# A change to a kernel

A Trainium2 kernel in Tile. Each change is traced through the code before it is run; then its result is given, and at the end why.

## The kernel

This version passes the check below. Parts that the changes do not touch are left out, as marked.

~~~python
from contextlib import ExitStack
import concourse.bass as bass
import concourse.tile as tile
from concourse import mybir
from concourse.bass import ds, ts
from concourse.masks import make_identity
from concourse._compat import with_exitstack
F32 = mybir.dt.float32
I32 = mybir.dt.int32
AF = mybir.ActivationFunctionType
ALU = mybir.AluOpType
AX = mybir.AxisListType
P = 128
EPS = 1e-5
NBIG = 32
RECIPROCALS_MIN, RECIPROCALS_MAX = 1e-20, 1e20
PARAMS = ["gn_w0", "gn_b0", "bq0", "bk0", "bv0", "bp0", "gn_w1", "gn_b1", "bq1", "bk1", "bv1", "bp1"]
@with_exitstack
def two_attention_blocks_kernel(
    ctx: ExitStack,
    tc: tile.TileContext,
    x: bass.AP,
# ... lines 23 to 26 left out
):
    nc = tc.nc
    B, C, T = x.shape
    KC = C // P
    HT = T // 2
    NS = T // P
    const = ctx.enter_context(tc.tile_pool(name="const", bufs=1))
    small = ctx.enter_context(tc.tile_pool(name="small", bufs=3))
    par = const.tile([P, 4 * len(PARAMS)], F32, name="par")
    nc.scalar.dma_start(par, params)
    gm = const.tile([P, 2, P], F32, name="gm")
    nc.scalar.dma_start(gm, gmat.rearrange("l p m -> p l m"))
    ident = const.tile([P, P], F32, name="ident")
    make_identity(nc, ident)
    ones = const.tile([P, P], F32, name="ones")
    nc.vector.memset(ones, 1.0)
    mhalf = const.tile([P, KC], F32, name="mhalf")
    nc.vector.memset(mhalf, -0.5)
    low_recs = const.tile([P, 2, P], F32, name="low_recs")
    nc.vector.memset(low_recs, 1.0)
    all_recs = const.tile([P, 2, P], F32, name="all_recs")
    nc.gpsimd.memset(all_recs, 0.0)
    def matmul(*args, **kw):
        tc.keep_in_program_order(nc.tensor.matmul(*args, **kw))
    def transpose(*args):
        tc.keep_in_program_order(nc.tensor.transpose(*args))
    def pcols(name):
        i = 4 * PARAMS.index(name)
        return par[:, i : i + 4]
    def pcol(name, c):
        return pcols(name)[:, c : c + 1]
    ubias = const.tile([P, KC], F32, name="ubias")
    obias = [const.tile([P, KC], F32, name=f"obias{i}") for i in range(2)]
    dram = ctx.enter_context(tc.tile_pool(name="dram", bufs=1, space=bass.MemoryType.DRAM))
    products = {n: dram.tile([C, C], F32, name=f"product_{n}") for n in "mz"}
    weights = {"q": w[0], "k": w[1], "v": w[2], "p": w[3], **products}
    class GroupNorm:
        def __init__(self, layer, uid):
            self.layer, self.uid = layer, uid
            self.mv = small.tile([P, KC, 2], F32, tag="mv", name=f"mv_{uid}")
            self.st = [None] * KC
        def half_stats(self, c, half, xh):
            if self.st[c] is None:
                self.st[c] = small.tile([P, 2, 6], F32, tag="bnst", bufs=4, name=f"bnst_{self.uid}_{c}")
            nc.vector.bn_stats(self.st[c][:, half, :], xh)
        def end_stats(self, c):
            nc.vector.bn_aggr(self.mv[:, c, :], self.st[c])
        def stats(self, c, xt):
            for i in range(2):
                self.half_stats(c, i, xt[:, ts(i, HT)])
            self.end_stats(c)
        def group_mean(self, ps):
            mean, var = self.mv[:, :, 0], self.mv[:, :, 1]
            matmul(ps, gm[:, self.layer, :], mean, start=True, stop=True)
            self.gmean = small.tile([P, KC], F32, tag="gmean", name=f"gmean_{self.uid}")
            nc.vector.tensor_copy(self.gmean, ps)
            d = small.tile([P, KC], F32, tag="d", name=f"d_{self.uid}")
            nc.vector.tensor_sub(d, mean, self.gmean)
            d2 = small.tile([P, KC], F32, tag="d2", name=f"d2_{self.uid}")
            nc.vector.tensor_mul(d2, d, d)
            self.dv = small.tile([P, KC], F32, tag="dv", name=f"dv_{self.uid}")
            nc.vector.tensor_add(self.dv, d2, var)
        def affine(self, ps):
            matmul(ps, gm[:, self.layer, :], self.dv, start=True, stop=True)
            ve = small.tile([P, KC], F32, tag="ve", name=f"ve_{self.uid}")
            nc.vector.tensor_scalar(ve, ps, EPS, None, ALU.add)
            rstd = small.tile([P, KC], F32, tag="rstd", name=f"rstd_{self.uid}")
            nc.gpsimd.tensor_tensor(rstd, ve, mhalf, ALU.pow)
            self.s = small.tile([P, KC], F32, tag="s", name=f"s_{self.uid}")
            nc.vector.tensor_mul(self.s, rstd, pcols(f"gn_w{self.layer}"))
            ms = small.tile([P, KC], F32, tag="ms", name=f"ms_{self.uid}")
            nc.vector.tensor_mul(ms, self.gmean, self.s)
            self.b = small.tile([P, KC], F32, tag="b", name=f"b_{self.uid}")
            nc.vector.tensor_sub(self.b, pcols(f"gn_b{self.layer}"), ms)
        def apply(self, engine, dst, src, c):
            s, b = self.s[:, c : c + 1], self.b[:, c : c + 1]
            if engine is nc.scalar:
                nc.scalar.activation(dst, src, AF.Identity, bias=b, scale=s)
            else:
                engine.tensor_scalar(dst, src, s, b, ALU.mult, ALU.add)
    def left_sums(lo, hi, s124, add, sub):
        n = len(lo)
        s1, s2, s4 = ([f(j) for j in range(n)] for f in s124)
        a11, a21, a12, a22 = [l[0] for l in lo], [l[1] for l in lo], [h[0] for h in hi], [h[1] for h in hi]
        steps = [lambda j=j: add(s1[j], a21[j], a22[j]) for j in range(n)]
        steps += [lambda j=j: sub(s2[j], s1[j], a11[j]) for j in range(n)]
        steps += [lambda j=j: sub(a21[j], a11[j], a21[j]) for j in range(n)]
        steps += [lambda j=j: sub(s4[j], a12[j], s2[j]) for j in range(n)]
        return {1: a11, 2: a12, 3: s4, 4: a22, 5: s1, 6: s2, 7: a21}, steps
    def right_sums(lo, hi, t124, sub):
        n = len(lo)
        t1, t2, t4 = ([f(j) for j in range(n)] for f in t124)
        b11, b12, b21, b22 = [l[0] for l in lo], [l[1] for l in lo], [h[0] for h in hi], [h[1] for h in hi]
        steps = [lambda j=j: sub(t1[j], b12[j], b11[j]) for j in range(n)]
        steps += [lambda j=j: sub(t2[j], b22[j], t1[j]) for j in range(n)]
        steps += [lambda j=j: sub(b12[j], b22[j], b12[j]) for j in range(n)]
        steps += [lambda j=j: sub(t4[j], b21[j], t2[j]) for j in range(n)]
        return {1: b11, 2: b21, 3: b22, 4: t4, 5: t1, 6: t2, 7: b12}, steps
    def main_path(ctx):
        big = ctx.enter_context(tc.tile_pool(name="big", bufs=NBIG))
        wpool = ctx.enter_context(tc.tile_pool(name="wpool", bufs=3))
        upool = ctx.enter_context(tc.tile_pool(name="upool", bufs=1))
        rpool = ctx.enter_context(tc.tile_pool(name="rpool", bufs=2))
        rowpool = ctx.enter_context(tc.tile_pool(name="rows", bufs=3, space=bass.MemoryType.DRAM))
        spool = ctx.enter_context(tc.tile_pool(name="spill", bufs=2, space=bass.MemoryType.DRAM))
        ps_acc = ctx.enter_context(tc.tile_pool(name="ps_acc", bufs=2, space=bass.MemoryType.PSUM))
        def big_tile(name, shape=(P, T)):
            return big.tile(list(shape), F32, tag="big", name=name)
        def pair_tile(name):
            return big_tile(name, (P, 2, HT))
        def acc_tile(name):
            return ps_acc.tile([P, HT], F32, tag="acc", name=name)
        ps_pools = []
        ps_stack = ctx.enter_context(ExitStack())
        def psum_pools(stage, bufs):
            finish()
            ps_stack.close()
            ps_pools[:] = [
                ps_stack.enter_context(
                    tc.tile_pool(name=f"ps_{stage}_{n}", bufs=bufs, space=bass.MemoryType.PSUM)
                ) for n in "abc"
            ]
        def load_x(b, c, what):
            t = big_tile(f"{what}_{b}_{c}")
            nc.sync.dma_start(t, x[b, c * P : (c + 1) * P, :])
            return t
        background = []
        def run_background(n):
            for _ in range(min(n, len(background))):
                background.pop(0)()
        tail = []
        def finish():
            while tail:
                tail.pop(0)()
        def wino(uid, mm, done, middle=(6, 2, 5, 7), hooks=(), after=(), back=2):
            hooks = list(hooks)
            ps, t1, u2, u3 = {}, {}, {}, {}
            bank = {1: "a", 2: "a", 6: "b", 7: "b", 4: "b", 5: "c", 3: "c"}
            def u_tile(what, i):
                return upool.tile([P, HT], F32, tag=f"{what}{i}", bufs=2 if what == "t" else 1, name=f"{what}{i}_{uid}")
            def upper(t, i, what):
                t[i] = u_tile(what, i)
                nc.vector.tensor_add(t[i], ps["b", i], t1[i])
            def step(p):
                n = bank[p]
                for i in range(2):
                    start = (n, i) not in ps
                    if start:
                        ps[n, i] = ps_pools["abc".index(n)].tile([P, HT], F32, tag="ps", name=f"ps{n}{i}_{uid}")
                    mm(p, i, ps[n, i], start)
                    if p == 1:
                        t1[i] = u_tile("t", i)
                        nc.scalar.copy(t1[i], ps["a", i])
                    elif p == 2:
                        done(i, 0, 0, ps["a", i], None)
                    elif p == 6:
                        upper(u2, i, "u")
                    elif p == 7:
                        upper(u3, i, "w")
                        done(i, 1, 1, ps["c", i], u3[i])
                    elif p == 4:
                        done(i, 1, 0, ps["b", i], t1[i])
                    elif p == 3:
                        done(i, 0, 1, ps["c", i], u2[i])
                run_background(back)
                for f in hooks.pop(0) if hooks else ():
                    f()
            step(1)
            finish()
            for p in middle:
                step(p)
            tail.extend([lambda: step(4), lambda: step(3), *after])
        wdram = {n: dram.tile([P, 7, 2, C // 2], F32, name=f"sums_{n}") for n in weights}
        def weight_factors(t):
            return {p: t[:, p - 1, :, :] for p in range(1, 8)}
        def prepare(n):
            t = wpool.tile([P, 7, 2, C // 2], F32, tag="w", name=f"prepare_{n}")
            half = lambda kh, mh: weights[n][ts(kh, C // 2), ts(mh, C // 2)].rearrange("(k p) m -> p k m", p=P)
            f = weight_factors(t)
            for p, kh, mh in ((1, 0, 0), (7, 0, 1), (4, 1, 1), (2, 1, 0)):
                nc.sync.dma_start(f[p], half(kh, mh))
            _, steps = left_sums(
                [(f[1], f[7])], [(f[2], f[4])], (lambda j: f[5], lambda j: f[6], lambda j: f[3]),
                nc.vector.tensor_add, nc.vector.tensor_sub,
            )
            return t, steps
        def keep(n, t):
            nc.sync.dma_start(wdram[n], t)
        uses = []
        for b in range(B):
            uses += ["v", "p", "q", "k", "m", "z"] if b + 1 < B else ["p", "m", "z"]
        loaded = []
        def load_weight():
            if uses:
                n = uses.pop(0)
                t = wpool.tile([P, 7, 2, C // 2], F32, tag="w", name=f"w_{n}_{len(uses)}")
                nc.sync.dma_start(t, wdram[n])
                loaded.append((n, t))
        def weight(n):
            name, t = loaded.pop(0)
            assert name == n
            return weight_factors(t)
        def image_factors(h, uid):
            tiles = [pair_tile(f"t{i}_{uid}") for i in (1, 2, 4)]
            halves = lambda t: (t[:, :HT], t[:, HT:])
            return right_sums(
                [halves(t) for t in h[:2]], [halves(t) for t in h[2:]],
                [lambda j, t=t: t[:, j, :] for t in tiles], nc.vector.tensor_sub,
            )
        def by_channel(wf, hf, uid, done, **kw):
            def mm(p, i, ps, start):
                for k in range(2):
                    matmul(ps, wf[p][:, k, ts(i, P)], hf[p][k], start=start and k == 0, stop=k == 1, skip_group_check=True)
            wino(uid, mm, done, **kw)
        def by_token(wf, hf, name, **kw):
            out = [big_tile(f"{name}_{j}", (P, 2, C)) for j in range(NS // 2)]
            def mm(p, i, ps, start):
                for jj in range(2):
                    for k in range(2):
                        matmul(
                            ps[:, ts(jj, C // 2)], hf[p][k][:, ts(2 * i + jj, P)], wf[p][:, k, :],
                            start=start and (jj, k) == (0, 0), stop=(jj, k) == (1, 1), skip_group_check=True,
                        )
            def done(i, r, c, ps, u):
                dst = out[2 * c + i][:, :, ts(r, C // 2)]
                src = ps.rearrange("p (a b) -> p a b", a=2)
                if u is None:
                    nc.scalar.copy(dst, src)
                else:
                    nc.vector.tensor_add(dst, src, u.rearrange("p (a b) -> p a b", a=2))
            wino(name, mm, done, **kw)
            return out
        def biased(out, bias):
            def done(i, r, c, ps, u):
                oc = 2 * r + i
                dst = out[oc][:, ts(c, HT)]
                if u is None:
                    nc.scalar.activation(dst, ps, AF.Identity, bias=bias[:, oc : oc + 1])
                else:
                    nc.vector.scalar_tensor_tensor(dst, ps, bias[:, oc : oc + 1], u, ALU.add, ALU.add)
            return done
        def channel_tiles(name):
            return [big_tile(f"{name}_{c}") for c in range(KC)]
        def conv(wf, hf, bias, name, **kw):
            out = channel_tiles(name)
            by_channel(wf, hf, name, biased(out, bias), **kw)
            return out
        def reciprocals(total, uid, across):
            sums = acc_tile(f"sums_{uid}")[:, : 2 * P].rearrange("p (a b) -> p a b", a=2)
            for i in range(4):
                matmul(sums[ts(i, 32), :, :], ones[:, :32], total[:, :, ts(i, P)], start=True, stop=True)
            rc = rpool.tile([P, 2, P], F32, tag="rc", name=f"rc_{uid}")
            nc.vector.reciprocal(rc, sums)
            nc.vector.tensor_tensor(low_recs, low_recs, rc, ALU.min)
            nc.gpsimd.tensor_tensor(all_recs, all_recs, rc, ALU.add)
            rows = rowpool.tile([2, 4, P], F32, tag="rows", name=f"rows_{uid}")
            nc.sync.dma_start(rows.rearrange("j i n -> i j n"), rc[0:P:32, :, :])
            if across:
                r = pair_tile(f"r_{uid}")
                for j in range(2):
                    row = rows[j : j + 1].rearrange("j i n -> j (i n)")
                    nc.sync.dma_start(r[:, j, :], row.to_broadcast([P, HT]))
            else:
                r = rpool.tile([P, HT], F32, tag="r", name=f"r_{uid}")
                for j in range(2):
                    row = rows[j : j + 1].rearrange("j i n -> j (i n)")
                    nc.sync.dma_start(r[ts(j, 64), :], row.to_broadcast([64, HT]))
            return r
        def attention0(b, q, k, v, extra):
            a = channel_tiles(f"a0_{b}")
            scaled = None
            n = 0
            for hp in range(KC):
                for tb in range(2):
                    uid = f"0_{b}_{hp}_{tb}"
                    total = pair_tile(f"sum_{uid}")
                    es = []
                    for s in range(NS):
                        sc = ps_pools[n % 3].tile([P, 2, HT], F32, tag="sc", name=f"sc_{uid}_{s}")
                        n += 1
                        for j in range(2):
                            matmul(
                                sc[:, j, :], k[hp][ts(j, 64), ts(s, P)], q[hp][ts(j, 64), ts(tb, HT)],
                                start=True, stop=True,
                            )
                        e = pair_tile(f"e_{uid}_{s}")
                        nc.scalar.activation(e, sc, AF.Exp, scale=(C // 8) ** -0.5)
                        if s == 1:
                            nc.vector.tensor_add(total, es[0], e)
                        elif s > 1:
                            nc.vector.tensor_add(total, total, e)
                        es.append(e)
                    for f in extra.pop(0) if extra else ():
                        f()
                    if scaled:
                        scaled()
                    av = acc_tile(f"av_{uid}")
                    for s in range(NS):
                        for j in range(2):
                            matmul(
                                av[ts(j, 64), :], v[s // 2][:, s % 2, hp * P + j * 64 : hp * P + (j + 1) * 64],
                                es[s][:, j, :], start=(s == 0), stop=(s == NS - 1),
                            )
                    for f in extra.pop(0) if extra else ():
                        f()
                    r = reciprocals(total, uid, False)
                    def scaled(hp=hp, tb=tb, av=av, r=r):
                        nc.vector.tensor_mul(a[hp][:, ts(tb, HT)], av, r)
            assert not extra
            return a, scaled
        def scores1(b, gf, hf, uid):
            e = [big_tile(f"e_{uid}_{s}") for s in range(NS)]
            total = pair_tile(f"sum_{uid}")
            flat = total.rearrange("p a b -> p (a b)")
            scale = C**-0.5
            halves = lambda t: (t[:, :HT], t[:, HT:])
            ef = {p: [] for p in range(1, 8)}
            def part(j):
                def mm(p, i, ps, start):
                    for k in range(2):
                        matmul(
                            ps, hf[p][k][:, ts(2 * j + i, P)], gf[p][k], start=start and k == 0, stop=k == 1, skip_group_check=True
                        )
                def done(i, r, c, ps, u):
                    s = 4 * c + 2 * j + i
                    dst = e[s][:, ts(r, HT)]
                    if u is None:
                        nc.scalar.activation(dst, ps, AF.Exp, scale=scale)
                    else:
                        nc.vector.tensor_add(dst, ps, u)
                        nc.scalar.activation(dst, dst, AF.Exp, scale=scale)
                    if (r, c) == (1, 0):
                        if s == 0:
                            background.append(lambda: nc.gpsimd.tensor_copy(flat, e[0]))
                        else:
                            background.append(lambda: nc.vector.tensor_add(flat, flat, e[s]))
                    elif (r, c) == (0, 1):
                        background.append(lambda: nc.vector.tensor_add(flat, flat, e[s]))
                        if i == 1:
                            t = [pair_tile(f"t{n}_{uid}_{j}") for n in (1, 2, 4)]
                            fs, steps = right_sums(
                                [halves(e[2 * j + n]) for n in range(2)], [halves(e[4 + 2 * j + n]) for n in range(2)],
                                [lambda n, t=t: t[:, n, :] for t in t], nc.vector.tensor_sub,
                            )
                            for p in fs:
                                ef[p] += fs[p]
                            background.extend(steps)
                wino(f"sc_{uid}_{j}", mm, done, middle=(6, 2, 5, 7) if j else (2, 5, 6, 7))
            for j in range(2):
                part(j)
            return e, total, ef
        def values1(b, zf, ef, r, xt, uid, hooks):
            def mm(p, i, ps, start):
                for k in range(4):
                    matmul(
                        ps, zf[p][k // 2][:, k % 2, ts(i, P)], ef[p][k], start=start and k == 0, stop=k == 3, skip_group_check=True
                    )
            def done(i, row, c, ps, u):
                oc = 2 * row + i
                o = upool.tile([P, HT], F32, tag="o", bufs=2, name=f"o_{uid}_{oc}_{c}")
                if u is None:
                    nc.vector.tensor_mul(o, ps, r[:, c, :])
                else:
                    nc.vector.tensor_add(o, ps, u)
                    nc.vector.tensor_mul(o, o, r[:, c, :])
                xh = xt[oc][:, ts(c, HT)]
                nc.vector.scalar_tensor_tensor(xh, o, obias[1][:, oc : oc + 1], xh, ALU.add, ALU.add)
                nc.sync.dma_start(out[b, oc * P : (oc + 1) * P, ts(c, HT)], xh)
            wino(f"av_{uid}", mm, done, middle=(2, 5, 6, 7), hooks=hooks, back=4)
        def raw(n, i):
            ts_ = [pair_tile(f"raw{n}_{h}") for h in range(2)]
            for h in range(2):
                nc.sync.dma_start(ts_[h], w[i, ts(h, C // 2), :].rearrange("(kc p) o -> p kc o", p=P))
            return [ts_[kc // 2][:, kc % 2, :] for kc in range(KC)]
        def natural(wt, nm):
            ts_ = [pair_tile(f"nat{nm}_{h}") for h in range(2)]
            t = [ts_[o // 2][:, o % 2, :] for o in range(KC)]
            for o in range(KC):
                pt = acc_tile(f"tr_w{nm}_{o}")
                for kc in range(KC):
                    transpose(pt[:, ts(kc, P)], wt[kc][:, ts(o, P)], ident)
                if o % 2 == 0:
                    nc.vector.tensor_copy(t[o], pt)
                else:
                    nc.scalar.copy(t[o], pt)
            return t
        def product(lhs, rhs, nm):
            ts_ = [pair_tile(f"prod{nm}_{h}") for h in range(2)]
            for ic in range(KC):
                ps = acc_tile(f"ps_w{nm}_{ic}")
                for kc in range(KC):
                    matmul(ps, lhs[kc][:, ts(ic, P)], rhs[kc], start=(kc == 0), stop=(kc == KC - 1))
                nc.scalar.copy(ts_[ic // 2][:, ic % 2, :], ps)
            for h in range(2):
                nc.sync.dma_start(products[nm][ts(h, C // 2), :].rearrange("(kc p) o -> p kc o", p=P), ts_[h])
        def bias_product(dst, lhs, vec, add, nm):
            for oc in range(KC):
                ps = acc_tile(f"ps_b{nm}_{oc}")
                for kc in range(KC):
                    matmul(
                        ps[:, 0:1], lhs[kc][:, ts(oc, P)], pcol(vec, kc), start=(kc == 0), stop=(kc == KC - 1)
                    )
                if add is None:
                    nc.vector.tensor_copy(dst[:, oc : oc + 1], ps[:, 0:1])
                else:
                    nc.vector.tensor_add(dst[:, oc : oc + 1], ps[:, 0:1], pcol(add, oc))
        def prologue():
            raw_k = raw("k", 5)
            raw_q = raw("q", 4)
            h0 = [load_x(0, c, "h0") for c in range(KC)]
            first = {n: prepare(n) for n in "vqk"}
            wk = natural(raw_k, "k")
            wq = natural(raw_q, "q")
            norm = GroupNorm(0, "0_0")
            for c in range(KC):
                norm.stats(c, h0[c])
            for f in first["v"][1]:
                f()
            product(wq, wk, "m")
            norm.group_mean(acc_tile("gmean_0_0")[:, :KC])
            bias_product(ubias, wk, "bq1", None, "u")
            norm.affine(acc_tile("gvar_0_0")[:, :KC])
            for c in range(KC):
                norm.apply(nc.scalar if c % 2 else nc.gpsimd, h0[c], h0[c], c)
            raw_v = raw("v", 6)
            raw_p = raw("p", 7)
            hf, steps = image_factors(h0, "h0_0")
            background.extend(steps)
            for n in "qk":
                background.extend(first[n][1])
            v = by_token(weight_factors(first["v"][0]), hf, "v0_0", middle=(2, 5, 6, 7), back=4)
            finish()
            run_background(len(background))
            for n in "vqk":
                keep(n, first[n][0])
            x1 = [load_x(1, c, "x1") for c in range(KC)] if B > 1 else []
            norm1 = GroupNorm(0, "0_1")
            background.extend(lambda c=c: norm1.stats(c, x1[c]) for c in range(len(x1)))
            q = conv(weight_factors(first["q"][0]), hf, pcols("bq0"), "q0_0")
            k = conv(weight_factors(first["k"][0]), hf, pcols("bk0"), "k0_0")
            finish()
            norm1.group_mean(acc_tile("gmean_0_1")[:, :KC])
            product(natural(raw_v, "v"), raw_p, "z")
            norm1.affine(acc_tile("gvar_0_1")[:, :KC])
            bias_product(obias[1], raw_p, "bv1", "bp1", "o")
            bias_product(obias[0], raw("p0", 3), "bv0", "bp0", "o0")
            later = []
            for n in "pmz":
                t, steps = prepare(n)
                later.append(steps)
                later.append([lambda n=n, t=t: keep(n, t), load_weight])
            return v, q, k, norm1, later
        psum_pools("first", 2)
        v, q, k, norm0, later = prologue()
        for b in range(B):
            more = b + 1 < B
            extra = [[] for _ in range(2 * 2 * KC)]
            for i, fs in enumerate(later):
                extra[i] += fs
            later = []
            if more:
                h0 = [load_x(b + 1, c, "h0") for c in range(KC)]
                hf0, steps = image_factors(h0, f"h0_{b + 1}")
                for c in range(KC):
                    extra[2 + c].append(lambda c=c: norm0.apply(nc.scalar, h0[c], h0[c], c))
                for i, f in enumerate(steps):
                    extra[8 + i].append(f)
            psum_pools(f"attention_{b}", 1)
            a, scaled = attention0(b, q, k, v, extra)
            psum_pools(f"products_{b}", 2)
            xt = [load_x(b, c, "x") for c in range(KC)]
            af, steps = image_factors(a, f"a_{b}")
            ends = [[], [scaled, lambda: background.extend(steps)]]
            spill = None
            if more:
                spill = spool.tile([3, KC, P, T], F32, tag="spill", name=f"spill_{b}")
                def store(i, tiles):
                    for c in range(KC):
                        nc.sync.dma_start(spill[i, c], tiles[c].rearrange("p a b -> p (a b)") if i == 2 else tiles[c])
                vn = by_token(
                    weight("v"), hf0, f"v0_{b + 1}", hooks=ends, after=[load_weight, lambda: store(2, vn)]
                )
            else:
                for f in sum(ends, []):
                    f()
                run_background(len(background))
            norm1 = GroupNorm(1, f"1_{b}")
            def residual(i, r, c, ps, u):
                oc = 2 * r + i
                xh = xt[oc][:, ts(c, HT)]
                nc.vector.scalar_tensor_tensor(xh, ps, obias[0][:, oc : oc + 1], xh, ALU.add, ALU.add)
                if u is not None:
                    nc.vector.tensor_add(xh, xh, u)
                background.append(lambda: norm1.half_stats(oc, c, xh))
                if c == 1 - r:
                    background.append(lambda: norm1.end_stats(oc))
            by_channel(weight("p"), af, f"p_{b}", residual, after=[load_weight])
            h1 = channel_tiles(f"h1_{b}")
            hf1, steps1 = image_factors(h1, f"h1_{b}")
            mean = lambda: norm1.group_mean(acc_tile(f"gmean_1_{b}")[:, :KC])
            affine = lambda: norm1.affine(acc_tile(f"gvar_1_{b}")[:, :KC])
            def normed():
                for c in range(KC):
                    norm1.apply((nc.scalar, nc.gpsimd)[c % 2] if more else (nc.scalar, nc.vector)[c % 2], h1[c], xt[c], c)
            if more:
                all_background = lambda: run_background(len(background))
                hooks = [[], [all_background], [mean], [affine], [normed, lambda: background.extend(steps1)]]
                qn = conv(
                    weight("q"), hf0, pcols("bq0"), f"q0_{b + 1}", hooks=hooks,
                    after=[load_weight, lambda: store(0, qn)],
                )
                kn = conv(
                    weight("k"), hf0, pcols("bk0"), f"k0_{b + 1}", after=[load_weight, lambda: store(1, kn)]
                )
                run_background(len(background))
            else:
                finish()
                run_background(len(background))
                mean()
                affine()
                normed()
                background.extend(steps1)
                run_background(len(background))
            g = conv(
                weight("m"), hf1, ubias, f"g1_{b}", after=[load_weight, lambda: background.extend(gsteps)]
            )
            stiles = [pair_tile(f"sg{i}_{b}") for i in (1, 2, 4)]
            halves = lambda t: (t[:, :HT], t[:, HT:])
            gf, gsteps = left_sums(
                [halves(t) for t in g[:2]], [halves(t) for t in g[2:]],
                [lambda j, t=t: t[:, j, :] for t in stiles], nc.vector.tensor_add, nc.vector.tensor_sub,
            )
            e, total, ef = scores1(b, gf, hf1, f"1_{b}")
            if b + 2 < B:
                norm0 = GroupNorm(0, f"0_{b + 2}")
                for c in range(KC):
                    def ahead(c=c, b=b):
                        norm0.stats(c, load_x(b + 2, c, "ahead"))
                    background.append(ahead)
            state = {}
            def sums():
                state["r"] = reciprocals(total, f"1_{b}", True)
            z = by_token(
                weight("z"), hf1, f"z1_{b}", hooks=[[], [], [], [], [sums]], back=3, after=[load_weight, lambda: background.extend(zsteps)],
            )
            run_background(len(background))
            if b + 2 < B:
                norm0.group_mean(acc_tile(f"gmean_0_{b + 2}")[:, :KC])
            stiles = [big_tile(f"sz{i}_{b}", (P, 2, 2, C // 2)) for i in (1, 2, 4)]
            halves = lambda t: (t[:, :, : C // 2], t[:, :, C // 2 :])
            zf, zsteps = left_sums(
                [halves(t) for t in z[:2]], [halves(t) for t in z[2:]],
                [lambda j, t=t: t[:, j, :, :] for t in stiles], nc.vector.tensor_add, nc.vector.tensor_sub,
            )
            hooks = [[] for _ in range(7)]
            if b + 2 < B:
                hooks[0].append(lambda: norm0.affine(acc_tile(f"gvar_0_{b + 2}")[:, :KC]))
            if more:
                q, k, v = ([None] * KC for _ in range(3))
                def fetch(i, c):
                    t = (pair_tile if i == 2 else big_tile)(f"{'qkv'[i]}0_{b + 1}_{c}_again")
                    nc.sync.dma_start(t.rearrange("p a b -> p (a b)") if i == 2 else t, spill[i, c])
                    (q, k, v)[i][c] = t
                order = [(0, 0), (1, 0)] + [(2, c) for c in range(KC)] + [(i, c) for c in range(1, KC) for i in range(2)]
                for n, (i, c) in enumerate(order):
                    hooks[(2, 4, 5, 6)[n // 3]].append(lambda i=i, c=c: fetch(i, c))
            values1(b, zf, ef, state["r"], xt, f"1_{b}", hooks)
        finish()
        good = small.tile([P, 2], F32, tag="good", name="good")
        for i, (t, op, limit, within) in enumerate(
            ((low_recs, ALU.min, RECIPROCALS_MIN, ALU.is_ge), (all_recs, ALU.add, RECIPROCALS_MAX, ALU.is_le))
        ):
            extreme = small.tile([P, 1], F32, tag="extreme", name=f"extreme{i}")
            nc.vector.tensor_reduce(extreme, t, AX.XY, op)
            nc.vector.tensor_scalar(good[:, i : i + 1], extreme, limit, None, within)
        both = small.tile([P, 1], F32, tag="both", name="both")
        nc.vector.tensor_mul(both, good[:, 0:1], good[:, 1:2])
        ps = acc_tile("ps_good")
        matmul(ps[0:1, 0:1], both, ones[:, 0:1], start=True, stop=True)
        nc.vector.tensor_scalar(flag, ps[0:1, 0:1], -1.0, float(P), ALU.mult, ALU.add)
    def general_path(b, ctx):
        imgs = ctx.enter_context(tc.tile_pool(name="gimg", bufs=1))
        qkpool = ctx.enter_context(tc.tile_pool(name="gqka", bufs=1))
        work = ctx.enter_context(tc.tile_pool(name="gwork", bufs=2))
        ps_sc = ctx.enter_context(tc.tile_pool(name="gps_sc", bufs=2, space=bass.MemoryType.PSUM))
        ps_acc = ctx.enter_context(tc.tile_pool(name="gps_acc", bufs=2, space=bass.MemoryType.PSUM))
        wpool = ctx.enter_context(tc.tile_pool(name="gw", bufs=2))
        def weight(n):
            t = wpool.tile([P, KC, C], F32, tag="w", name=f"g_w_{n}")
            nc.sync.dma_start(t, weights[n].rearrange("(kc p) o -> p kc o", p=P))
            return t
        def acc_tile(name):
            return ps_acc.tile([P, HT], F32, tag="acc", name=name)
        def normed(layer, xt):
            norm = GroupNorm(layer, f"general_{layer}")
            for c in range(KC):
                norm.stats(c, xt[c])
            norm.group_mean(acc_tile(f"g_gmean_{layer}")[:, :KC])
            norm.affine(acc_tile(f"g_gvar_{layer}")[:, :KC])
            h = [imgs.tile([P, T], F32, tag=f"h{c}", name=f"g_h{layer}_{c}") for c in range(KC)]
            for c in range(KC):
                norm.apply(nc.vector, h[c], xt[c], c)
            return h
        def by_channel(wt, h, biases, name):
            t = [qkpool.tile([P, T], F32, tag=f"{name}{oc}", name=f"g_{name}_{oc}") for oc in range(KC)]
            for oc in range(KC):
                for th in range(2):
                    ps = acc_tile(f"g_ps_{name}_{oc}_{th}")
                    for kc in range(KC):
                        nc.tensor.matmul(
                            ps, wt[:, kc, ts(oc, P)], h[kc][:, ts(th, HT)], start=(kc == 0), stop=(kc == KC - 1)
                        )
                    nc.vector.tensor_scalar(t[oc][:, ts(th, HT)], ps, biases[:, oc : oc + 1], None, ALU.add)
            return t
        def by_token(wt, h, name):
            t = qkpool.tile([P, NS, C], F32, tag="v", name=f"g_{name}")
            for s in range(NS):
                ps = acc_tile(f"g_ps_{name}_{s}")
                for kc in range(KC):
                    nc.tensor.matmul(ps, h[kc][:, ts(s, P)], wt[:, kc, :], start=(kc == 0), stop=(kc == KC - 1))
                nc.vector.tensor_copy(t[:, s, :], ps)
            return t
        def softmax_transposed(score, scale, uid):
            sc = ps_sc.tile([P, T], F32, tag="sc", name=f"g_sc_{uid}")
            for sh in range(2):
                score(sc[:, ts(sh, HT)], sh)
            top = work.tile([P, 1], F32, tag="top", name=f"g_top_{uid}")
            nc.vector.tensor_reduce(top, sc, AX.X, ALU.max)
            ntop = work.tile([P, 1], F32, tag="ntop", name=f"g_ntop_{uid}")
            nc.vector.tensor_scalar(ntop, top, -scale, None, ALU.mult)
            e = work.tile([P, T], F32, tag="e", name=f"g_e_{uid}")
            rsum = work.tile([P, 1], F32, tag="rsum", name=f"g_rsum_{uid}")
            nc.scalar.activation(e, sc, AF.Exp, bias=ntop, scale=scale, accum_out=rsum)
            rinv = work.tile([P, 1], F32, tag="rinv", name=f"g_rinv_{uid}")
            nc.vector.reciprocal(rinv, rsum)
            nc.vector.tensor_scalar(e, e, rinv, None, ALU.mult)
            eT = work.tile([P, NS, P], F32, tag="eT", name=f"g_eT_{uid}")
# ... lines 664 to 669 left out
        xt = [imgs.tile([P, T], F32, tag=f"x{c}", name=f"g_x_{c}") for c in range(KC)]
# ... lines 671 to 676 left out
        a = [qkpool.tile([P, T], F32, tag=f"a{c}", name=f"g_a_{c}") for c in range(KC)]
# ... lines 678 to 682 left out
                    def score(dst, sh, rows=rows):
                        nc.tensor.matmul(dst, q[hp][rows, ts(t, P)], k[hp][rows, ts(sh, HT)], start=True, stop=True)
# ... lines 685 to 692 left out
        for oc in range(KC):
# ... lines 694 to 705 left out
            def score(dst, sh):
                for kc in range(KC):
                    nc.tensor.matmul(
                        dst, g[kc][:, ts(t, P)], h[kc][:, ts(sh, HT)], start=(kc == 0), stop=(kc == KC - 1)
                    )
# ... lines 711 to 721 left out
    flag = const.tile([1, 1], I32, name="flag")
# ... lines 723 to 728 left out
def kernel(**inputs):
# ... lines 730 to 733 left out
    B, C, H, W = x.shape
    NH, KC = 8, C // P
# ... lines 736 to 756 left out
    args = [nc.dram_tensor(n, a.shape, mybir.dt.from_np(a.dtype), kind="ExternalInput").ap() for n, a in arrays.items()]
    args.append(nc.dram_tensor("out", (B, C, H * W), F32, kind="ExternalOutput").ap())
# ... lines 759 to 763 left out
~~~

## The check

Each version is built for the chip and then run in the instruction-level simulator with its race detector on. The run must end, and the outputs must be finite and agree with the reference within bounds. A version can fail by a data race, a semaphore race, a deadlock, NaN or inf, wrong values, a read of memory that it has not written, or a refusal by the build. The simulator fills memory that was never written with NaN and refuses most reads of bytes that still belong to an earlier tile. Tile gives a tile its slot at its first write; tiles of one tag take their slots in the order in which the code first writes them, while other ready work may be reordered; a deadlock over slots is found when the kernel is built.

## Change 1, to the kernel above

~~~diff
--- before.py
+++ after.py
@@ -92,11 +92,11 @@
             nc.vector.tensor_scalar(ve, ps, EPS, None, ALU.add)
             rstd = small.tile([P, KC], F32, tag="rstd", name=f"rstd_{self.uid}")
             nc.gpsimd.tensor_tensor(rstd, ve, mhalf, ALU.pow)
-            self.s = small.tile([P, KC], F32, tag="s", name=f"s_{self.uid}")
+            self.s = small.tile([P, KC], F32, tag="s", bufs=4, name=f"s_{self.uid}")
             nc.vector.tensor_mul(self.s, rstd, pcols(f"gn_w{self.layer}"))
             ms = small.tile([P, KC], F32, tag="ms", name=f"ms_{self.uid}")
             nc.vector.tensor_mul(ms, self.gmean, self.s)
-            self.b = small.tile([P, KC], F32, tag="b", name=f"b_{self.uid}")
+            self.b = small.tile([P, KC], F32, tag="b", bufs=4, name=f"b_{self.uid}")
             nc.vector.tensor_sub(self.b, pcols(f"gn_b{self.layer}"), ms)
         def apply(self, engine, dst, src, c):
             s, b = self.s[:, c : c + 1], self.b[:, c : c + 1]
@@ -212,9 +212,10 @@
             return t, steps
         def keep(n, t):
             nc.sync.dma_start(wdram[n], t)
-        uses = []
-        for b in range(B):
-            uses += ["v", "p", "q", "k", "m", "z"] if b + 1 < B else ["p", "m", "z"]
+        uses = ["q", "p", "k", "v"] if B > 1 else ["p"]
+        for b in range(1, B):
+            uses += ["m", "p", "z"] + (["q", "k", "v"] if b + 1 < B else [])
+        uses += ["m", "z"]
         loaded = []
         def load_weight():
             if uses:
@@ -334,7 +335,7 @@
                         nc.vector.tensor_mul(a[hp][:, ts(tb, HT)], av, r)
             assert not extra
             return a, scaled
-        def scores1(b, gf, hf, uid):
+        def scores1(b, gf, hf, uid, hooks):
             e = [big_tile(f"e_{uid}_{s}") for s in range(NS)]
             total = pair_tile(f"sum_{uid}")
             flat = total.rearrange("p a b -> p (a b)")
@@ -371,7 +372,7 @@
                             for p in fs:
                                 ef[p] += fs[p]
                             background.extend(steps)
-                wino(f"sc_{uid}_{j}", mm, done, middle=(6, 2, 5, 7) if j else (2, 5, 6, 7))
+                wino(f"sc_{uid}_{j}", mm, done, middle=(6, 2, 5, 7) if j else (2, 5, 6, 7), hooks=() if j else hooks)
             for j in range(2):
                 part(j)
             return e, total, ef
@@ -478,77 +479,72 @@
             return v, q, k, norm1, later
         psum_pools("first", 2)
         v, q, k, norm0, later = prologue()
-        for b in range(B):
-            more = b + 1 < B
-            extra = [[] for _ in range(2 * 2 * KC)]
-            for i, fs in enumerate(later):
-                extra[i] += fs
-            later = []
-            if more:
-                h0 = [load_x(b + 1, c, "h0") for c in range(KC)]
-                hf0, steps = image_factors(h0, f"h0_{b + 1}")
-                for c in range(KC):
-                    extra[2 + c].append(lambda c=c: norm0.apply(nc.scalar, h0[c], h0[c], c))
-                for i, f in enumerate(steps):
-                    extra[8 + i].append(f)
-            psum_pools(f"attention_{b}", 1)
-            a, scaled = attention0(b, q, k, v, extra)
-            psum_pools(f"products_{b}", 2)
-            xt = [load_x(b, c, "x") for c in range(KC)]
+        spills = {}
+        def load_again(b, c, what):
+            t = big_tile(f"{what}_{b}_{c}")
+            nc.sync.dma_start(t, spills[b][c])
+            return t
+        def all_background():
+            run_background(len(background))
+        def begun(load, norm, b, what):
+            t = [None] * KC
+            def start(c):
+                t[c] = load(b, c, what)
+            return (
+                t, [lambda c=c: start(c) for c in range(KC)],
+                [lambda c=c: norm.apply(nc.scalar, t[c], t[c], c) for c in range(KC)],
+            )
+        def attention_steps(a, scaled, b):
             af, steps = image_factors(a, f"a_{b}")
-            ends = [[], [scaled, lambda: background.extend(steps)]]
-            spill = None
-            if more:
-                spill = spool.tile([3, KC, P, T], F32, tag="spill", name=f"spill_{b}")
-                def store(i, tiles):
-                    for c in range(KC):
-                        nc.sync.dma_start(spill[i, c], tiles[c].rearrange("p a b -> p (a b)") if i == 2 else tiles[c])
-                vn = by_token(
-                    weight("v"), hf0, f"v0_{b + 1}", hooks=ends, after=[load_weight, lambda: store(2, vn)]
-                )
-            else:
-                for f in sum(ends, []):
-                    f()
-                run_background(len(background))
-            norm1 = GroupNorm(1, f"1_{b}")
+            return af, [[], [scaled, lambda: background.extend(steps)]]
+        def projection(b, af, xt):
+            norm = GroupNorm(1, f"1_{b}")
             def residual(i, r, c, ps, u):
                 oc = 2 * r + i
                 xh = xt[oc][:, ts(c, HT)]
                 nc.vector.scalar_tensor_tensor(xh, ps, obias[0][:, oc : oc + 1], xh, ALU.add, ALU.add)
                 if u is not None:
                     nc.vector.tensor_add(xh, xh, u)
-                background.append(lambda: norm1.half_stats(oc, c, xh))
+                background.append(lambda: norm.half_stats(oc, c, xh))
                 if c == 1 - r:
-                    background.append(lambda: norm1.end_stats(oc))
-            by_channel(weight("p"), af, f"p_{b}", residual, after=[load_weight])
-            h1 = channel_tiles(f"h1_{b}")
-            hf1, steps1 = image_factors(h1, f"h1_{b}")
-            mean = lambda: norm1.group_mean(acc_tile(f"gmean_1_{b}")[:, :KC])
-            affine = lambda: norm1.affine(acc_tile(f"gvar_1_{b}")[:, :KC])
-            def normed():
+                    background.append(lambda: norm.end_stats(oc))
+            def store():
+                spills[b] = spool.tile([KC, P, T], F32, tag="spill", name=f"spill_{b}")
                 for c in range(KC):
-                    norm1.apply((nc.scalar, nc.gpsimd)[c % 2] if more else (nc.scalar, nc.vector)[c % 2], h1[c], xt[c], c)
-            if more:
-                all_background = lambda: run_background(len(background))
-                hooks = [[], [all_background], [mean], [affine], [normed, lambda: background.extend(steps1)]]
-                qn = conv(
-                    weight("q"), hf0, pcols("bq0"), f"q0_{b + 1}", hooks=hooks,
-                    after=[load_weight, lambda: store(0, qn)],
-                )
-                kn = conv(
-                    weight("k"), hf0, pcols("bk0"), f"k0_{b + 1}", after=[load_weight, lambda: store(1, kn)]
-                )
-                run_background(len(background))
-            else:
-                finish()
-                run_background(len(background))
-                mean()
-                affine()
-                normed()
-                background.extend(steps1)
-                run_background(len(background))
+                    nc.sync.dma_start(spills[b][c], xt[c])
+            by_channel(weight("p"), af, f"p_{b}", residual, after=[load_weight, store])
+            return norm
+        def norm_hooks(norm, uid):
+            return [
+                [], [], [all_background], [lambda: norm.group_mean(acc_tile(f"gmean_{uid}")[:, :KC])],
+                [lambda: norm.affine(acc_tile(f"gvar_{uid}")[:, :KC])],
+            ]
+        def keys_and_values(b, hf, hooks):
+            norm = None
+            if b + 1 < B:
+                norm = GroupNorm(0, f"0_{b + 1}")
+                for c in range(KC):
+                    background.append(lambda c=c: norm.stats(c, load_x(b + 1, c, "ahead")))
+            k = conv(weight("k"), hf, pcols("bk0"), f"k0_{b}", hooks=hooks, after=[load_weight])
+            hooks = [[all_background], [], [], [], []]
+            if norm:
+                hooks[1].append(lambda: norm.group_mean(acc_tile(f"gmean_0_{b + 1}")[:, :KC]))
+                hooks[3].append(lambda: norm.affine(acc_tile(f"gvar_0_{b + 1}")[:, :KC]))
+            v = by_token(weight("v"), hf, f"v0_{b}", hooks=hooks, after=[load_weight])
+            return k, v, norm
+        def queries(b, h, hooks=()):
+            hf, steps = image_factors(h, f"h0_{b}")
+            background.extend(steps)
+            q = conv(
+                weight("q"), hf, pcols("bq0"), f"q0_{b}", middle=(2, 5, 6, 7), hooks=hooks, back=4, after=[load_weight],
+            )
+            return hf, q
+        def layer1_scores(b, h, hooks):
+            hf, steps = image_factors(h, f"h1_{b}")
+            background.extend(steps)
             g = conv(
-                weight("m"), hf1, ubias, f"g1_{b}", after=[load_weight, lambda: background.extend(gsteps)]
+                weight("m"), hf, ubias, f"g1_{b}", middle=(2, 5, 6, 7), hooks=hooks, back=4,
+                after=[load_weight, lambda: background.extend(gsteps)],
             )
             stiles = [pair_tile(f"sg{i}_{b}") for i in (1, 2, 4)]
             halves = lambda t: (t[:, :HT], t[:, HT:])
@@ -556,41 +552,73 @@
                 [halves(t) for t in g[:2]], [halves(t) for t in g[2:]],
                 [lambda j, t=t: t[:, j, :] for t in stiles], nc.vector.tensor_add, nc.vector.tensor_sub,
             )
-            e, total, ef = scores1(b, gf, hf1, f"1_{b}")
-            if b + 2 < B:
-                norm0 = GroupNorm(0, f"0_{b + 2}")
-                for c in range(KC):
-                    def ahead(c=c, b=b):
-                        norm0.stats(c, load_x(b + 2, c, "ahead"))
-                    background.append(ahead)
+            return hf, gf
+        def layer1_rest(b, hf, gf, hooks, ahead):
+            e, total, ef = scores1(b, gf, hf, f"1_{b}", hooks)
             state = {}
             def sums():
                 state["r"] = reciprocals(total, f"1_{b}", True)
             z = by_token(
-                weight("z"), hf1, f"z1_{b}", hooks=[[], [], [], [], [sums]], back=3, after=[load_weight, lambda: background.extend(zsteps)],
+                weight("z"), hf, f"z1_{b}", hooks=[[], [], [], [], [sums]], back=3,
+                after=[load_weight, lambda: background.extend(zsteps)],
             )
-            run_background(len(background))
-            if b + 2 < B:
-                norm0.group_mean(acc_tile(f"gmean_0_{b + 2}")[:, :KC])
+            all_background()
+            xt = [load_again(b, c, "x") for c in range(KC)]
             stiles = [big_tile(f"sz{i}_{b}", (P, 2, 2, C // 2)) for i in (1, 2, 4)]
             halves = lambda t: (t[:, :, : C // 2], t[:, :, C // 2 :])
             zf, zsteps = left_sums(
                 [halves(t) for t in z[:2]], [halves(t) for t in z[2:]],
                 [lambda j, t=t: t[:, j, :, :] for t in stiles], nc.vector.tensor_add, nc.vector.tensor_sub,
             )
-            hooks = [[] for _ in range(7)]
-            if b + 2 < B:
-                hooks[0].append(lambda: norm0.affine(acc_tile(f"gvar_0_{b + 2}")[:, :KC]))
-            if more:
-                q, k, v = ([None] * KC for _ in range(3))
-                def fetch(i, c):
-                    t = (pair_tile if i == 2 else big_tile)(f"{'qkv'[i]}0_{b + 1}_{c}_again")
-                    nc.sync.dma_start(t.rearrange("p a b -> p (a b)") if i == 2 else t, spill[i, c])
-                    (q, k, v)[i][c] = t
-                order = [(0, 0), (1, 0)] + [(2, c) for c in range(KC)] + [(i, c) for c in range(1, KC) for i in range(2)]
-                for n, (i, c) in enumerate(order):
-                    hooks[(2, 4, 5, 6)[n // 3]].append(lambda i=i, c=c: fetch(i, c))
-            values1(b, zf, ef, state["r"], xt, f"1_{b}", hooks)
+            values1(b, zf, ef, state["r"], xt, f"1_{b}", ahead)
+        for b in range(B):
+            extra = [[] for _ in range(2 * 2 * KC)]
+            for i, fs in enumerate(later):
+                extra[i] += fs
+            later = []
+            h, loads, applies = [], [], []
+            if b > 0:
+                h, loads, applies = begun(load_again, norm1, b - 1, "h1")
+            elif B > 1:
+                h, loads, applies = begun(load_x, norm0, 1, "h0")
+            for f in loads:
+                f()
+            for i, f in enumerate(applies):
+                extra[2 * i + 3].append(f)
+            psum_pools(f"attention_{b}", 1)
+            a, scaled = attention0(b, q, k, v, extra)
+            psum_pools(f"products_{b}", 2)
+            xt = [load_x(b, c, "x") for c in range(KC)]
+            af, ends = attention_steps(a, scaled, b)
+            if b > 0:
+                hf, gf = layer1_scores(b - 1, h, ends)
+                norm1 = projection(b, af, xt)
+                if b + 1 < B:
+                    h, loads, applies = begun(load_x, norm0, b + 1, "h0")
+                else:
+                    h, loads, applies = begun(load_again, norm1, b, "h1")
+                ahead = [loads, [], *([f] for f in applies)]
+                layer1_rest(b - 1, hf, gf, norm_hooks(norm1, f"1_{b}"), ahead)
+                if b + 1 < B:
+                    hf, q = queries(b + 1, h)
+                    k, v, norm0 = keys_and_values(b + 1, hf, ())
+            elif B > 1:
+                hf, q = queries(1, h, ends)
+                norm1 = projection(0, af, xt)
+                k, v, norm0 = keys_and_values(1, hf, norm_hooks(norm1, "1_0"))
+            else:
+                for f in sum(ends, []):
+                    f()
+                all_background()
+                norm1 = projection(0, af, xt)
+                finish()
+                for f in sum(norm_hooks(norm1, "1_0"), []):
+                    f()
+                h, loads, applies = begun(load_again, norm1, 0, "h1")
+                for f in loads + applies:
+                    f()
+        hf, gf = layer1_scores(B - 1, h, ())
+        layer1_rest(B - 1, hf, gf, (), ())
         finish()
         good = small.tile([P, 2], F32, tag="good", name="good")
         for i, (t, op, limit, within) in enumerate(
~~~

### Trace

1. Diff, hunk by hunk.
 - `affine`: tags `s` and `b` in `small` go from 3 to 4 slots of `[P, KC]`.
 - `uses`: a new order of weight names for `load_weight` and `weight` (tag `w`, 3 slots).
 - `scores1`: takes `hooks` and passes them to part 0 only.
 - Main loop: the q/k/v spill becomes a spill of xt, `[KC, P, T]`, in a DRAM pool with `bufs=2`. Among the new helpers are `begun`, `attention_steps`, `projection`, `norm_hooks`, `keys_and_values`, `queries`, `layer1_scores` and `layer1_rest`. Layer 1 of image b-1 now runs beside layer 0 of image b. The tags touched include `big` (32), `bnst` (4), `mv` (3), `acc` (2), `w` and `spill`.

2. `s` and `b`: is the growth legal? Each slot is small (16 data bytes per partition). The order of first writes is 0_0, 0_1, 1_0, 0_2, 1_1 and so on. Few are live together, because `norm0` waits only from `keys_and_values` to the applies in the next `values1`. Four slots suffice.

3. `uses` against `assert name == n`. For B > 1 the list is q, p, k, v, then m, p, z (q, k, v) for each b, then m, z.
 - Calls at b=0: `queries` q, `projection` p, `keys_and_values` k, v.
 - Calls at b=1: m, p, z, then q, k, v if more; at the end m, z.
 - The three `load_weight` calls in `later` preload q, p, k. Taking q and then p leaves one loaded; the finish in p's wino then adds v.
 The names match on every trip, and `wdram` p is kept at extra[1], before its load at extra[3].

4. Factor steps in `queries` with `middle=(2, 5, 6, 7), back=4`. Step 1 reads b11, then four steps make t1 and t2; step 2 reads b21, then four steps make b12 and t4. Then `scaled` runs and 8 af steps are queued, and steps 5 and 6 run them 4 and 4. Every sum is traced before its matmul, and `background` is empty when `projection` begins.

5. `gsteps` at b≥1: they are queued by g's tail inside the projection's first `finish()`. Projection steps 6, 2, 5 and 7 run 2 each, so all 8 are traced before `scores1` reads `gf`. This closes.

6. `spill`: `store` is the tail of p, after `step(3)`, so all residual writes precede it. `spills[b]` is first written in the scores of `layer1_rest(b-1, ...)`, after the last read of `spills[b-2]`.

7. `big` near its tightest point, `values1` hooks[0]: h[2], h[3] and t4 3, e 8, ef 6, z 4, r 1, xt 4 make 26 of 32, and `loads` asks for 4 more. Is this a cycle? h[2], h[3] and t4 are freed by z's steps 4 and 3. Those need z tiles already written, hf, the `w` tile of z, PSUM and `upool`, not the loads. Then 23 + 4 + 3 (sz) = 30. No cycle follows.

8. Statistics slots at b=0. In `projection(0, af, xt)` the order is step 1, finish, then 6, 2, 5, 7 with `back=2`.
 - Step 2 calls `done(i, 0, 0, ...)`, which queues `half_stats` for oc 0 and 1; the same step runs both.
 - Step 7 calls `done(i, 1, 1, ...)`, which queues oc 2 and 3; both run.
 Four tiles `bnst_1_0_0` to `bnst_1_0_3` are now open, all 4 slots of `bufs=4`. No `end_stats` is queued yet: `if c == 1 - r` holds only for (1, 0) and (0, 1), which are steps 4 and 3 in `tail`.

9. Then `keys_and_values(1, hf, norm_hooks(...))`. With `b + 1 < B`, that is B > 2, it appends `norm.stats(c, load_x(b + 1, c, "ahead"))` four times before the k conv begins.
 - k's `step(1)` runs 2 from the queue: stats(0) and stats(1) of `0_2`.
 - Only afterwards does `finish()` trace p's step 4, queueing half and end for oc 2 and 3; its own `run_background(2)` traces stats(2) and stats(3).
 - p's step 3 queues the ends of oc 0 and 1, and traces half 2 and end 2 of `1_0`.
 So the code writes `bnst_0_2_0` as a fifth tile while four are held, and their closing `bn_aggr` stands later.

10. Can the schedule go round this by taking the later `bn_aggr` of `1_0` first? For `bnst` alone it could: the later `half_stats` write a tile already begun, and p's matmuls do not depend on the new statistics. The other tag must be checked: `nc.vector.bn_aggr(self.mv[:, c, :], self.st[c])`.
 - `mv_0_2` is first written by `end_stats(0)` inside stats(0), traced at k's step 1.
 - `mv_1_0` is first written by end 2, traced in p's step 3, later.
 Tiles of tag `mv` are first written in code order, so `mv_1_0` must follow `mv_0_2`. That free `mv` slots exist (3, with the prologue's two finished) does not alter that order.

11. The chain: `bn_stats` into `bnst_0_2_0` needs a `bnst` slot; a slot is freed only by a `bn_aggr` of `1_0`; the first of those is the first write of `mv_1_0`; that follows the first write of `mv_0_2`; that is the `bn_aggr` reading `bnst_0_2_0`. This closes on itself. The old code traced `ahead` after layer 1's norm had ended, so its two sets never overlapped like this.

12. Does it depend on B? Yes, B > 2 is needed. The earlier code's `b + 2 < B` branches and the new `B > 1` and `b + 1 < B` branches suit longer batches, but do not prove one.

13. Remaining places. At b≥1 `keys_and_values` comes after the projection's statistics were flushed by `all_background` in `norm_hooks`, so no second cycle arises there. Operands stay legal: `nc.scalar` applies on SBUF, and no GpSimd access to PSUM is added, which the Trainium skill's PSUM page forbids.

14. Forecast: no wrong order of values was found. The cycle over `bnst` and `mv` at b=0 holds on every schedule once B exceeds 2, and would be found when the kernel is built. Should B be 2, the riskiest access is the load of h in `values1`.

Verdict before the run: it deadlocks (chance of passing: 17 in 100).

### Result

The version deadlocked.

~~~text
DeadlockException: Deadlock detected!
Tile bnst_0_2_0_1563 (needed by I-1564, InstBNStats from kernel.py::71) is waiting for a slot of tag 'bnst' of pool 'small' (bufs=4); all of that tag's slots are held by bnst_1_0_0_1520, bnst_1_0_1_1522, bnst_1_0_2_1542, bnst_1_0_3_1544.
Tile w_p_39_1700 (needed by I-1701, InstDMACopy from kernel.py::224) is waiting for a slot of tag 'w' of pool 'wpool' (bufs=3); all of that tag's slots are held by w_k_42_971, w_m_40_1603, w_v_41_1502.
If the tiles on a line above must be live at the same time, raise bufs= for their tag or give some of them another tag.
  line 787, in kernel: with tile.TileContext(nc) as tc:
~~~

## Trying a fix

Steps 8 to 11 found it: bnst_1_0_0 to bnst_1_0_3 fill bufs=4, so bnst_0_2_0 waits; w_p_39 waits behind w_k_42's ordered matmuls. A fifth slot breaks the cycle. Separately, `ahead` leaves the fourth apply in the tail, after t2 reads h[3]; it must move to step 7.

~~~diff
--- before.py
+++ after.py
@@ -68,5 +68,5 @@
         def half_stats(self, c, half, xh):
             if self.st[c] is None:
-                self.st[c] = small.tile([P, 2, 6], F32, tag="bnst", bufs=4, name=f"bnst_{self.uid}_{c}")
+                self.st[c] = small.tile([P, 2, 6], F32, tag="bnst", bufs=5, name=f"bnst_{self.uid}_{c}")
             nc.vector.bn_stats(self.st[c][:, half, :], xh)
         def end_stats(self, c):
@@ -598,5 +598,5 @@
                 else:
                     h, loads, applies = begun(load_again, norm1, b, "h1")
-                ahead = [loads, [], *([f] for f in applies)]
+                ahead = [loads, [], *([f] for f in applies[:2]), applies[2:]]
                 layer1_rest(b - 1, hf, gf, norm_hooks(norm1, f"1_{b}"), ahead)
                 if b + 1 < B:
~~~

Each `stats` of 0_2 opens and closes one tile, so the fifth slot serves all four in turn and mv_1_0 can follow mv_0_2. It costs 64 padded bytes per partition. The hidden wrong value goes too: hook 4, after step 7, applies h[2] and h[3] before the next conv's sums. The main risk left is `big`: 30 live tiles plus three new sums exceed 32, but t4 can wait for the step 3 matmuls, which need no new tile. Chance of passing: 77 in 100.

The patched version passed the check.

The run confirms that a fifth slot removes the deadlock. The patch cures the fault and keeps the change, at 64 more padded bytes per partition. The move of the fourth apply was not tested alone and stays unproven. "The hidden wrong value" rests on the code, as no run showed one, and "must move to step 7" names one way of several. The patched version was not run on a chip.

## Why change 1 failed

The rule that decides comes from the check's text: tiles of one tag are first written in code order. It rests on `mv`, which the message does not name, so the closing `bn_aggr` of the older set cannot go first.

Before the change `ahead` was queued after `scores1`, when `norm1` had ended, so the two sets never met. With one slot over, each tile of the new set is opened and closed in turn, so the cycle is gone rather than hidden.

The second hunk rests on a rule about order: a read traced before an in-place write takes the old data, and Tile keeps that order without complaint. In the failing version `values1` popped its sixth hook, the last apply, in its own step 4. That stood in `tail`, behind the next conv's `step(1)` and its four sums, of which the second `t2` reads `h[3]`. No run showed wrong numbers from it.

On a chip. The build stops while the instructions are being ordered, so no program exists and nothing reaches a chip.

The trace in hindsight. The forecast of a deadlock was right. Steps 8 to 11 decided it, and they hold.

Step 12 left the batch open. The message settles it: `w_k_42` is the third name popped, so `uses` held 45 names, and 4 + 3(B - 1) + 3(B - 2) + 2 = 6B - 3 gives B = 8. The trace did not name the second line of the message, a consequence of the first.

Step 4 followed the factor sums up to their matmuls, but not the applies up to the sums, so step 14 found no wrong order of values where the code has one. The pass of the patched version bears out steps 3 and 7: the weight names match, and `big` does not deadlock.

To carry over. When a change queues a new statistics pass beside one still unfinished, count the open tiles of the shared tag at the first write of the new pass. Then check whether the writes that would free a slot must follow the new pass through another shared tag. Where hooks outnumber the steps before the tail, check that nothing traced ahead of the tail reads what the last hook writes.
